# Cross-attention phase: the transposed maxima get a home in the output bank, and the tensor and vector engine steps are reordered

A Trainium2 kernel in raw Bass, reviewed for correctness before it was run.

## The reference

~~~python
import numpy as np
import jax
import jax.numpy as jnp
def _softmax(x, axis=-1):
    return jax.nn.softmax(x, axis=axis)
def _gelu(x):
    return jax.nn.gelu(x, approximate=True)
def _silu(x):
    return jax.nn.silu(x)
def _sigmoid(x):
    return jax.nn.sigmoid(x)
def _layernorm(x, axis=-1, eps=1e-05):
    m = jnp.mean(x, axis=axis, keepdims=True)
    v = jnp.var(x, axis=axis, keepdims=True)
    return (x - m) / jnp.sqrt(v + eps)
def _scatter_add(tgt, idx, src, axis=0):
    return tgt.at[idx].add(src)
def _segment_sum(src, seg, n):
    return jax.ops.segment_sum(src, seg, n)
kernel_name = 'mk_perceiver_d1_seqx_r4_20f892'
def setup_inputs(seed: int=0):
    np.random.seed(seed)
    _w = jnp.asarray
    def _rec_inputs():
        import jax
        import jax.numpy as jnp
        _rk = jax.random.key(seed)
        x = -0.0002928 + 1 * jax.random.normal(jax.random.fold_in(_rk, 1), (128, 32, 256), jnp.float32)
        _lenS = 32 - jax.random.randint(jax.random.fold_in(_rk, 7), (128,), 0, max(1, 32 // 4) + 1, jnp.int32)
        _lenS2 = 257 - jax.random.randint(jax.random.fold_in(_rk, 8), (128,), 0, max(1, 257 // 4) + 1, jnp.int32)
        _ctx_1024P = jax.random.normal(jax.random.fold_in(_rk, 11), (128, 16, 256), jnp.float32)
        _ctx_1024c = jax.random.dirichlet(jax.random.fold_in(_rk, 511), 0.3 * jnp.ones((16,), jnp.float32), (128, 257))
        _ctx_1024t = jnp.einsum('bsk,bkd->bsd', _ctx_1024c, _ctx_1024P)
        _ctx_1024t = _ctx_1024t * jax.lax.rsqrt(jnp.mean(jnp.square(_ctx_1024t)) + 1e-12) * 0.953939
        ctx_1024 = -1.39393e-06 + 0.999914 * (_ctx_1024t + 0.3 * jax.random.normal(jax.random.fold_in(_rk, 611), (128, 257, 256), jnp.float32))
        return (x, ctx_1024)
    x, ctx_1024 = _rec_inputs()
    def _L0_xattn_setup():
        import jax, jax.numpy as jnp
        import numpy as np
        D_MODEL = 256
        N_HEAD = 16
        D_HEAD = D_MODEL // N_HEAD
        key = jax.random.key(seed)
        ks = jax.random.split(key, 6)
        B, L, M = (2, 512, 512)
        q = jax.random.normal(ks[0], (B, L, D_MODEL), dtype=jnp.float32)
        kv = jax.random.normal(ks[1], (B, L, D_MODEL), dtype=jnp.float32)
        mem = jax.random.normal(ks[2], (B, M, D_MODEL), dtype=jnp.float32)
        s = 1.0 / np.sqrt(D_MODEL)
        w_q = jax.random.normal(ks[3], (D_MODEL, D_MODEL), dtype=jnp.float32) * s
        w_kv = jax.random.normal(ks[4], (D_MODEL, 2 * D_HEAD), dtype=jnp.float32) * s
        w_concat = jax.random.normal(ks[5], (D_MODEL, D_MODEL), dtype=jnp.float32) * s
        return {'q': q, 'kv': kv, 'mem': mem, 'w_q': w_q, 'w_kv': w_kv, 'w_concat': w_concat}
    _L0_xattn_all = _L0_xattn_setup()
    _L0_xattn_in = {k: v for k, v in _L0_xattn_all.items() if k in ('w_q', 'w_kv', 'w_concat')}
    del _L0_xattn_all
    def _L0_attn_setup():
        import jax, jax.numpy as jnp
        import numpy as np
        B, S, HID = (4, 256, 256)
        H = 8
        HD = HID // H
        NQ = 8
        RATIO = 0.5
        FF = 4 * HID
        EPS_COS = 1e-08
        LN_EPS = 1e-05
        def _layernorm(x, g, b):
            m = jnp.mean(x, axis=-1, keepdims=True)
            v = jnp.var(x, axis=-1, keepdims=True)
            return (x - m) * jax.lax.rsqrt(v + LN_EPS) * g + b
        key = jax.random.key(seed)
        ks = jax.random.split(key, 24)
        sc = 0.02
        inp = {'x': jax.random.normal(ks[0], (B, S, HID), jnp.float32), 'Wq': jax.random.normal(ks[1], (H, HID, HD)) * sc, 'bq': jnp.zeros((H, HD)), 'Wk': jax.random.normal(ks[2], (H, HID, HD)) * sc, 'bk': jnp.zeros((H, HD)), 'Wv': jax.random.normal(ks[3], (H, HID, HD)) * sc, 'bv': jnp.zeros((H, HD)), 'Wc2q': jax.random.normal(ks[4], (H, HD, NQ)) * sc, 'bc2q': jnp.zeros((H, NQ)), 'Wo': jax.random.normal(ks[5], (HID, HID)) * sc, 'bo': jnp.zeros((HID,)), 'g1': jnp.ones((HID,)), 'beta1': jnp.zeros((HID,)), 'g2': jnp.ones((HID,)), 'beta2': jnp.zeros((HID,)), 'W1': jax.random.normal(ks[6], (HID, FF)) * sc, 'b1': jnp.zeros((FF,)), 'Wm': jax.random.normal(ks[7], (FF, NQ)) * sc, 'bm': jnp.zeros((NQ,)), 'Wqo': jax.random.normal(ks[8], (NQ, FF)) * sc, 'bqo': jnp.zeros((FF,)), 'W2': jax.random.normal(ks[9], (FF, HID)) * sc, 'b2': jnp.zeros((HID,))}
        return inp
    _L0_attn_all = _L0_attn_setup()
    _L0_attn_in = {k: v for k, v in _L0_attn_all.items() if k in ('Wq', 'bq', 'Wk', 'bk', 'Wv', 'bv', 'Wc2q', 'bc2q', 'Wo', 'bo', 'g1', 'beta1', 'g2', 'beta2', 'W1', 'b1', 'Wm', 'bm', 'Wqo', 'bqo', 'W2', 'b2')}
    del _L0_attn_all
    def _L0_ffn_setup():
        import jax, jax.numpy as jnp
        import numpy as np
        B, S, D = (2, 128, 256)
        E, K, I = (16, 8, 256)
        I_SH = 256
        ROUTE_SCALE = 2.826
        key = jax.random.key(seed)
        ks = jax.random.split(key, 8)
        s = 0.02
        return {'x': jax.random.normal(ks[0], (B, S, D), dtype=jnp.float32), 'gate_w': jax.random.normal(ks[1], (E, D), dtype=jnp.float32) * s, 'expert_bias': jnp.zeros((E,), dtype=jnp.float32), 'w_gate': jax.random.normal(ks[2], (E, I, D), dtype=jnp.float32) * s, 'w_up': jax.random.normal(ks[3], (E, I, D), dtype=jnp.float32) * s, 'w_down': jax.random.normal(ks[4], (E, D, I), dtype=jnp.float32) * s, 'shared_gate_w': jax.random.normal(ks[5], (I_SH, D), dtype=jnp.float32) * s, 'shared_up_w': jax.random.normal(ks[6], (I_SH, D), dtype=jnp.float32) * s, 'shared_down_w': jax.random.normal(ks[7], (D, I_SH), dtype=jnp.float32) * s}
    _L0_ffn_all = _L0_ffn_setup()
    _L0_ffn_in = {k: v for k, v in _L0_ffn_all.items() if k in ('gate_w', 'expert_bias', 'w_gate', 'w_up', 'w_down', 'shared_gate_w', 'shared_up_w', 'shared_down_w')}
    del _L0_ffn_all
    return {'x': x, 'ctx_1024': ctx_1024, 'L0_xattn_w_q': _L0_xattn_in['w_q'], 'L0_xattn_w_kv': _L0_xattn_in['w_kv'], 'L0_xattn_w_concat': _L0_xattn_in['w_concat'], 'L0_attn_Wq': _L0_attn_in['Wq'], 'L0_attn_bq': _L0_attn_in['bq'], 'L0_attn_Wk': _L0_attn_in['Wk'], 'L0_attn_bk': _L0_attn_in['bk'], 'L0_attn_Wv': _L0_attn_in['Wv'], 'L0_attn_bv': _L0_attn_in['bv'], 'L0_attn_Wc2q': _L0_attn_in['Wc2q'], 'L0_attn_bc2q': _L0_attn_in['bc2q'], 'L0_attn_Wo': _L0_attn_in['Wo'], 'L0_attn_bo': _L0_attn_in['bo'], 'L0_attn_g1': _L0_attn_in['g1'], 'L0_attn_beta1': _L0_attn_in['beta1'], 'L0_attn_g2': _L0_attn_in['g2'], 'L0_attn_beta2': _L0_attn_in['beta2'], 'L0_attn_W1': _L0_attn_in['W1'], 'L0_attn_b1': _L0_attn_in['b1'], 'L0_attn_Wm': _L0_attn_in['Wm'], 'L0_attn_bm': _L0_attn_in['bm'], 'L0_attn_Wqo': _L0_attn_in['Wqo'], 'L0_attn_bqo': _L0_attn_in['bqo'], 'L0_attn_W2': _L0_attn_in['W2'], 'L0_attn_b2': _L0_attn_in['b2'], 'L0_ffn_gate_w': _L0_ffn_in['gate_w'], 'L0_ffn_expert_bias': _L0_ffn_in['expert_bias'], 'L0_ffn_w_gate': _L0_ffn_in['w_gate'], 'L0_ffn_w_up': _L0_ffn_in['w_up'], 'L0_ffn_w_down': _L0_ffn_in['w_down'], 'L0_ffn_shared_gate_w': _L0_ffn_in['shared_gate_w'], 'L0_ffn_shared_up_w': _L0_ffn_in['shared_up_w'], 'L0_ffn_shared_down_w': _L0_ffn_in['shared_down_w']}
def reference(x, ctx_1024, L0_xattn_w_q, L0_xattn_w_kv, L0_xattn_w_concat, L0_attn_Wq, L0_attn_bq, L0_attn_Wk, L0_attn_bk, L0_attn_Wv, L0_attn_bv, L0_attn_Wc2q, L0_attn_bc2q, L0_attn_Wo, L0_attn_bo, L0_attn_g1, L0_attn_beta1, L0_attn_g2, L0_attn_beta2, L0_attn_W1, L0_attn_b1, L0_attn_Wm, L0_attn_bm, L0_attn_Wqo, L0_attn_bqo, L0_attn_W2, L0_attn_b2, L0_ffn_gate_w, L0_ffn_expert_bias, L0_ffn_w_gate, L0_ffn_w_up, L0_ffn_w_down, L0_ffn_shared_gate_w, L0_ffn_shared_up_w, L0_ffn_shared_down_w):
    import jax
    import jax.numpy as jnp
    def _L0_xattn_ref(q, kv, mem, w_q, w_kv, w_concat):
        import jax, jax.numpy as jnp
        import numpy as np
        D_MODEL = 256
        N_HEAD = 16
        D_HEAD = D_MODEL // N_HEAD
        B, L, D = q.shape
        c = jnp.concatenate([mem, kv], axis=1)
        qh = (q @ w_q).reshape(B, L, N_HEAD, D_HEAD).transpose(0, 2, 1, 3)
        kvp = c @ w_kv
        k, v = (kvp[..., :D_HEAD], kvp[..., D_HEAD:])
        attn_score = jnp.einsum('bhid,bjd->bhij', qh, k) / np.sqrt(D_HEAD)
        attn_prob = jax.nn.softmax(attn_score, axis=-1)
        out = jnp.einsum('bhij,bjd->bhid', attn_prob, v)
        out = out.transpose(0, 2, 1, 3).reshape(B, L, D)
        return out @ w_concat
    def _L0_attn_ref(x, Wq, bq, Wk, bk, Wv, bv, Wc2q, bc2q, Wo, bo, g1, beta1, g2, beta2, W1, b1, Wm, bm, Wqo, bqo, W2, b2):
        import jax, jax.numpy as jnp
        import numpy as np
        B, S, HID = (4, 256, 256)
        H = 8
        HD = HID // H
        NQ = 8
        RATIO = 0.5
        FF = 4 * HID
        EPS_COS = 1e-08
        LN_EPS = 1e-05
        def _layernorm(x, g, b):
            m = jnp.mean(x, axis=-1, keepdims=True)
            v = jnp.var(x, axis=-1, keepdims=True)
            return (x - m) * jax.lax.rsqrt(v + LN_EPS) * g + b
        Q = jnp.einsum('bsh,nhd->bnsd', x, Wq) + bq[None, :, None, :]
        K = jnp.einsum('bsh,nhd->bnsd', x, Wk) + bk[None, :, None, :]
        V = jnp.einsum('bsh,nhd->bnsd', x, Wv) + bv[None, :, None, :]
        qq = jnp.einsum('bnsd,ndq->bnsq', Q, Wc2q) + bc2q[None, :, None, :]
        kq = jnp.einsum('bnsd,ndq->bnsq', K, Wc2q) + bc2q[None, :, None, :]
        qn = jnp.linalg.norm(qq, axis=-1)
        kn = jnp.linalg.norm(kq, axis=-1)
        dots = jnp.einsum('bnsq,bntq->bnst', qq, kq)
        fid = dots / jnp.maximum(qn[..., :, None] * kn[..., None, :], EPS_COS)
        qw = fid * (1.0 + 0.1 * jnp.sin(fid * jnp.pi))
        cw = jnp.einsum('bnsd,bntd->bnst', Q, K) / np.sqrt(HD).astype(np.float32)
        aw = RATIO * qw + (1.0 - RATIO) * cw
        probs = jax.nn.softmax(aw, axis=-1)
        heads = jnp.einsum('bnst,bntd->bnsd', probs, V)
        attn = heads.transpose(0, 2, 1, 3).reshape(x.shape[0], x.shape[1], HID)
        attn = attn @ Wo + bo
        x1 = _layernorm(x + attn, g1, beta1)
        h = x1 @ W1 + b1
        qm = h @ Wm + bm
        qe = jnp.tanh(qm) * jnp.cos(qm * (jnp.pi / 4))
        ha = qe @ Wqo + bqo
        ff = ha @ W2 + b2
        out = _layernorm(x1 + ff, g2, beta2)
        return out
    def _L0_ffn_ref(x, gate_w, expert_bias, w_gate, w_up, w_down, shared_gate_w, shared_up_w, shared_down_w):
        import jax, jax.numpy as jnp
        import numpy as np
        B, S, D = (2, 128, 256)
        E, K, I = (16, 8, 256)
        I_SH = 256
        ROUTE_SCALE = 2.826
        gates = jnp.einsum('bsd,ed->bse', x, gate_w)
        scores = jax.nn.sigmoid(gates.astype(jnp.float32))
        sel_scores = scores + expert_bias
        _, inds = jax.lax.top_k(sel_scores, K)
        selected = jnp.take_along_axis(scores, inds, axis=-1)
        selected = selected / selected.sum(axis=-1, keepdims=True)
        selected = selected * ROUTE_SCALE
        onehot = jax.nn.one_hot(inds, E, dtype=selected.dtype)
        combine = jnp.einsum('bske,bsk->bse', onehot, selected)
        hg = jnp.einsum('bsd,eid->bsei', x, w_gate)
        hu = jnp.einsum('bsd,eid->bsei', x, w_up)
        h = jax.nn.silu(hg) * hu
        ye = jnp.einsum('bsei,edi->bsed', h, w_down)
        y = jnp.einsum('bsed,bse->bsd', ye, combine).astype(x.dtype)
        g = jnp.einsum('bsd,id->bsi', x, shared_gate_w)
        u = jnp.einsum('bsd,id->bsi', x, shared_up_w)
        y = y + jnp.einsum('bsi,di->bsd', jax.nn.silu(g) * u, shared_down_w)
        return y
    x = x + _L0_xattn_ref(_layernorm(x, axis=-1), ctx_1024, ctx_1024, L0_xattn_w_q, L0_xattn_w_kv, L0_xattn_w_concat)
    x = x + _L0_attn_ref(_layernorm(x, axis=-1), L0_attn_Wq, L0_attn_bq, L0_attn_Wk, L0_attn_bk, L0_attn_Wv, L0_attn_bv, L0_attn_Wc2q, L0_attn_bc2q, L0_attn_Wo, L0_attn_bo, L0_attn_g1, L0_attn_beta1, L0_attn_g2, L0_attn_beta2, L0_attn_W1, L0_attn_b1, L0_attn_Wm, L0_attn_bm, L0_attn_Wqo, L0_attn_bqo, L0_attn_W2, L0_attn_b2)
    x = x + _L0_ffn_ref(_layernorm(x, axis=-1), L0_ffn_gate_w, L0_ffn_expert_bias, L0_ffn_w_gate, L0_ffn_w_up, L0_ffn_w_down, L0_ffn_shared_gate_w, L0_ffn_shared_up_w, L0_ffn_shared_down_w)
    return x
_drawn_inputs = setup_inputs
def setup_inputs(seed=0):
    import zlib
    import numpy as np
    out = dict(_drawn_inputs(seed))
    spreads = {'L0_attn_bq': (0.0, 0.8),
     'L0_attn_bk': (0.0, 0.8),
     'L0_attn_bv': (0.0, 0.525),
     'L0_attn_bc2q': (0.0, 0.8),
     'L0_attn_bo': (0.0, 0.1),
     'L0_attn_g1': (1.0, 0.2),
     'L0_attn_beta1': (0.0, 0.1),
     'L0_attn_g2': (1.0, 0.2),
     'L0_attn_beta2': (0.0, 0.1),
     'L0_attn_b1': (0.0, 0.8),
     'L0_attn_bm': (0.0, 0.8),
     'L0_attn_bqo': (0.0, 0.285),
     'L0_attn_b2': (0.0, 0.1),
     'L0_ffn_expert_bias': (0.0, 0.8)}
    factors = {'L0_attn_Wq': 8.0,
     'L0_attn_Wk': 8.0,
     'L0_attn_Wc2q': 8.0,
     'L0_attn_W1': 8.0,
     'L0_attn_Wm': 8.0,
     'L0_attn_Wqo': 8.0,
     'L0_ffn_gate_w': 8.0,
     'L0_ffn_w_gate': 7.174,
     'L0_ffn_w_up': 7.086,
     'L0_ffn_w_down': 7.096,
     'L0_ffn_shared_gate_w': 6.817,
     'L0_ffn_shared_up_w': 6.363,
     'L0_ffn_shared_down_w': 6.366}
    for name, (base, spread) in spreads.items():
        noise = np.random.default_rng([zlib.crc32(name.encode()), seed]).standard_normal(out[name].shape)
        drawn = base * np.exp(spread * noise) if base else spread * noise
        out[name] = jnp.asarray(drawn.astype(out[name].dtype))
    for name, factor in factors.items():
        out[name] = (out[name] * factor).astype(out[name].dtype)
    return out
~~~

## The kernel before

This version passed the check below.

Parts that the change does not touch are left out, as marked.

~~~python
from contextlib import ExitStack
import concourse.bass as bass
from concourse import mybir
F32 = mybir.dt.float32
F32R = mybir.dt.float32r
BF16 = mybir.dt.bfloat16
ALU = mybir.AluOpType
ACT = mybir.ActivationFunctionType
AX = mybir.AxisListType.X
P = 128
B, S, D = 128, 32, 256
FF = 1024
KEYS = 257
NT = B * S
GB = P // S
G = B // GB
KT = D // P
SH, SD, NQ = 8, 32, 8
XH, XD = 16, 16
LN_EPS = 1e-5
PI = 3.14159265
RATIO = 0.5
EPS_COS = 1e-8
NE = 16
ROUTE_SCALE = 2.826
STRUCK = -1e30
TILE = 512
TILES = NT // TILE
STOP = 0
SLOT = XD
MAXROW = 7 * SLOT
K_PART_OF_SLOT = (0, 0, 0, 1, 1, 1, 2)
class Pair:
# ... lines 34 to 43 left out
    def span(self, size):
# ... lines 45 to 47 left out
        return bass.ds(self.n * (2 * size) + self.p * size, size)
def over_groups(eng, step, tail=None):
    last = G // 2 - 1
    step(Pair(0, 0), None, Pair(0, 1))
    step(Pair(0, 1), Pair(0, 0), Pair(1, 0))
    with eng.Fori(1, last) as n:
        step(Pair(n, 0), Pair(n - 1, 1), Pair(n, 1))
        step(Pair(n, 1), Pair(n, 0), Pair(n + 1, 0))
    step(Pair(last, 0), Pair(last - 1, 1), Pair(last, 1))
    step(Pair(last, 1), Pair(last, 0), None)
    if tail:
        tail(Pair(last, 1))
def semaphores(nc, ctx):
    used = []
    def sem(name):
        used.append(ctx.enter_context(nc.semaphore(name)))
        return used[-1]
    def clear():
        numbers = sorted(h.num for h in used)
        with nc.Block() as block:
            @block.sync
            def _(sp):
                first = numbers[0]
                for here, after in zip(numbers, numbers[1:] + [None]):
                    if after != here + 1:
                        sp.sem_clear(range(first, here + 1))
                        first = after
    ctx.callback(clear)
    return sem
def phase_keys(nc, t, w, x, ctx_t):
    with ExitStack() as ctx:
        sb = lambda name, shape, dt=F32: ctx.enter_context(nc.sbuf_tensor(name, shape, dt))
        pb = lambda name, shape, dt=F32: ctx.enter_context(nc.psum_tensor(name, shape, dt))
# ... lines 81 to 111 left out
        LOADS = 11
        with nc.Block() as block:
            @block.sync
            def _(sp):
                for dst, src in ((wkv, w["wkv"]), (wq, w["wq"]), (sel_f, w["sel"]), (t["ident"], w["ident"]),
# ... lines 117 to 119 left out
                    sp.dma_start(dst[:] if hasattr(dst, "ap") and not isinstance(dst, bass.AP) else dst, src).then_inc(w_in, 16)
                def step(g, prev, after):
                    if not g.first():
                        sp.wait_ge(s["kv_sum"], g.count(less=2))
# ... lines 124 to 129 left out
            def _(pe):
# ... lines 131 to 173 left out
                pe.wait_ge(consts, 2)
                def step(g, prev, after):
                    project(g)
                    turn_x(g)
                    if prev:
                        spread_keys(prev)
                        turn_values(prev)
                    queries(g)
                def tail(g):
# ... lines 183 to 186 left out
            def _(act):
# ... lines 188 to 206 left out
                def queries_out(g):
                    act.wait_ge(s["q_sum"], g.count())
                    nc.scalar.mul(t["q_all"][:, g.span(1), :].rearrange("p a n -> p (a n)"), q_ps[:, 0:D], float(XD) ** -0.5)\
                        .then_inc(s["q_out"], 1)
                def step(g, prev, after):
                    copies(g)
                    if prev:
                        keys_out(prev)
                    queries_out(g)
                over_groups(act, step, keys_out)
            @block.gpsimd
            def _(pool):
                pool.wait_ge(w_in, 16 * LOADS)
                def step(g, prev, after):
                    pool.wait_ge(s["aggr"], g.count())
                    nc.gpsimd.tensor_tensor(var_eps[:, g.p, :], mean_var[:, g.p, 1:2], t["eps"][:, 0:1], ALU.add).then_inc(s["eps_added"], 1)
# ... lines 223 to 228 left out
            def _(dve):
# ... lines 230 to 238 left out
                def split(g):
# ... lines 240 to 243 left out
                    if not g.first():
                        dve.wait_ge(s["val_turned"], g.count(less=2))
                    nc.vector.tensor_scalar(last_kv[:, g.p, :], t["ident"][:], kv[:, g.p, KEYS - 1:KEYS], None, ALU.mult)\
                        .then_inc(s["last_spread"], 1)
                    dve.wait_ge(s["kv_hi"], g.count())
                    nc.vector.tensor_tensor(kv_low[:, g.p, :], kv[:, g.p, :], kv_parts[:, g.p, 0, :], ALU.subtract).then_inc(s["kv_rest"], 1)
                    dve.wait_ge(s["kv_rest"], g.count())
                    nc.vector.tensor_copy(kv_parts[:, g.p, 1, :], kv_low[:, g.p, :]).then_inc(s["kv_mid"], 1)
                    dve.wait_ge(s["kv_mid"], g.count())
                    nc.vector.tensor_tensor(kv_parts[:, g.p, 2, :], kv_low[:, g.p, :], kv_parts[:, g.p, 1, :], ALU.subtract)\
                        .then_inc(s["kv_lo"], 1)
                def normalise(g):
                    dve.wait_ge(s["rstd_out"], g.count())
                    if not g.first():
                        dve.wait_ge(s["xn_turned"], g.count(less=2))
                    nc.vector.tensor_scalar(xn[:, g.p, :], x_sb[:, g.p, :], mean_var[:, g.p, 0:1], rstd[:, g.p, :],
                                            ALU.subtract, ALU.mult).then_inc(s["xn_out"], 1)
                def values_out(g):
                    dve.wait_ge(s["val_turned"], g.count())
                    v_new = val_ps[:, 0:3].rearrange("p c (b r) -> p c b r", b=GB)
                    nc.vector.tensor_copy(t["v_all"][:, 0:2, g.span(GB), 0:XD], v_new[:, 0:2, :, XD:]).then_inc(s["val_out"], 1)
                    nc.vector.tensor_copy(t["v_all"][:, 2, g.span(GB), 0:XD], v_new[:, 2, :, XD:]).then_inc(s["last_out"], 1)
                def step(g, prev, after):
                    stats_of(g)
                    normalise(g)
                    split(g)
                    if prev:
                        values_out(prev)
                over_groups(dve, step, values_out)
def phase_cross(nc, t):
    with ExitStack() as ctx:
        sb = lambda name, shape, dt=F32: ctx.enter_context(nc.sbuf_tensor(name, shape, dt))
        pb = lambda name, shape, dt=F32: ctx.enter_context(nc.psum_tensor(name, shape, dt))
        sem = semaphores(nc, ctx)
        ident_b = sb("ident_b", [P, P], BF16)
        zero = sb("zero", [P, 1])
        pause = sb("pause_b", [P, 4])
        q_wide = sb("q_wide", [P, 2, XH, 8, SLOT], BF16)
        q_now = sb("q_now", [P, XH, SLOT])
        q_rest = sb("q_rest", [P, XH, SLOT])
        q_stack = sb("q_stack", [P, 2, GB, XH, S], BF16)
        v_now = sb("v_now", [P, 2, 3, GB, 2 * XD])
        k_last = sb("k_last", [P, 2, GB], BF16)
        top = sb("top", [P, 2, GB, 4])
        top_rest = sb("top_rest", [P, GB, 4])
        top_wide = sb("top_wide", [P, 2, P], BF16)
        top_parts = top_wide[:, :, 0:12 * GB].rearrange("p a (b c k) -> p a b c k", b=GB, c=3)
        top_rows = sb("top_rows", [12 * GB, 2, P], BF16)
        probs = sb("probs", [P, 2, GB, 2, 512])
        probs_last = sb("probs_last", [P, 2, 512])
        heads = sb("heads", [P, XH, 2 * XD])
        inv_sum = sb("inv_sum", [P, XH])
        s_ps = pb("s_ps", [P, 2, 2, 512])
        t_ps = pb("t_ps", [P, 2, 512])
        o_ps = pb("o_ps", [P, 512])
        m_ps = pb("m_ps", [P, 1024], BF16)
        top_in = [sem(f"top_in{p}") for p in range(2)]
        s = {n: sem(n + "_b") for n in (
            "consts", "q_copied", "wide_hi", "wide_rest", "wide_mid", "wide_lo", "wide_out", "v_copied", "k_copied", "paused",
            "turned0", "turned1", "stack_out0", "stack_out1", "s_sum0", "s_sum1", "top_out0", "top_out1",
            "top_hi", "top_rest", "top_mid", "top_lo", "top_turned", "top_row_out",
            "t_sum0", "t_sum1", "exp0", "exp1", "o_sum", "heads_turned", "inv_out", "attn_out")}
        with nc.Block() as block:
            @block.sync
            def _(sp):
                def step(g, prev, after):
                    sp.wait_ge(s["top_row_out"], g.count())
                    for b in range(GB):
                        sp.dma_start(q_stack[MAXROW:MAXROW + 3, g.p, b].rearrange("p h t -> p (h t)"),
                                     top_rows[12 * b:12 * (b + 1), g.p, :]).then_inc(top_in[g.p], 16)
                over_groups(sp, step)
            @block.gpsimd
            def _(pool):
                nc.gpsimd.memset(zero[:], 0.0).then_inc(s["consts"], 1)
                nc.gpsimd.memset(q_wide[:, :, :, 7, :], 0.0).then_inc(s["consts"], 1)
                pool.wait_ge(s["consts"], 4)
                def pause_for(i):
                    nc.gpsimd.tensor_tensor(pause[:, i:i + 1], zero[:], zero[:], ALU.add).then_inc(s["paused"], 1)
                def widen(g):
                    wide = q_wide[:, g.p]
                    none = zero[:, 0:1].unsqueeze(2).broadcast_to([P, XH, SLOT])
                    if not g.first():
                        pool.wait_ge(s["turned1"], g.count(less=2))
                    if not g.is_zero():
                        pool.wait_ge(s["wide_out"], g.count(per=2, less=2))
                    pause_for(0)
                    nc.gpsimd.tensor_copy(q_now[:].rearrange("p h d -> p (h d)"), t["q_all"][:, g.span(1), :].rearrange("p a n -> p (a n)"))\
                        .then_inc(s["q_copied"], 1)
                    pool.wait_ge(s["q_copied"], g.count())
                    nc.gpsimd.tensor_tensor(wide[:, :, 0, :], q_now[:], none, ALU.add).then_inc(s["wide_hi"], 1)
                    pool.wait_ge(s["wide_hi"], g.count())
                    nc.gpsimd.tensor_tensor(q_rest[:], q_now[:], wide[:, :, 0, :], ALU.subtract).then_inc(s["wide_rest"], 1)
                    pool.wait_ge(s["wide_rest"], g.count())
                    nc.gpsimd.tensor_tensor(wide[:, :, 1, :], q_rest[:], none, ALU.add).then_inc(s["wide_mid"], 1)
                    pool.wait_ge(s["wide_mid"], g.count())
                    nc.gpsimd.tensor_tensor(wide[:, :, 2, :], q_rest[:], wide[:, :, 1, :], ALU.subtract).then_inc(s["wide_lo"], 1)
                    pool.wait_ge(s["wide_lo"], g.count())
                    pause_for(1)
                    nc.gpsimd.tensor_copy(wide[:, :, 3:6, :].rearrange("p h a d -> p h (a d)"),
                                          wide[:, :, 0:3, :].rearrange("p h a d -> p h (a d)")).then_inc(s["wide_out"], 1)
                    nc.gpsimd.tensor_copy(wide[:, :, 6, :], wide[:, :, 0, :]).then_inc(s["wide_out"], 1)
                def stage(g):
                    if not g.first():
                        pool.wait_ge(s["o_sum"], g.count(less=2))
                        pause_for(2 + g.p)
                    nc.gpsimd.tensor_copy(v_now[:, g.p].rearrange("p c b r -> p c (b r)"),
                                          t["v_all"][:, :, g.span(GB), :].rearrange("p c b r -> p c (b r)")).then_inc(s["v_copied"], 1)
                    nc.gpsimd.tensor_copy(k_last[:, g.p, :], t["k_all"][:, g.span(GB), KEYS - 1]).then_inc(s["k_copied"], 1)
                def step(g, prev, after):
                    widen(g)
                    if prev:
                        stage(prev)
                over_groups(pool, step, stage)
            @block.tensor
            def _(pe):
                pe.wait_ge(s["consts"], 4)
                def turn_queries(g, r):
                    pe.wait_ge(s["wide_out"], g.count(per=2))
                    if r == 1:
                        pe.wait_ge(s["stack_out0"], g.count())
                    elif not g.is_zero():
                        pe.wait_ge(s["top_row_out"], g.count(less=1))
                    for h in range(8):
                        mm = nc.tensor.transpose(m_ps[:, P * h:P * (h + 1)], q_wide[:, g.p, 8 * r + h].rearrange("p a d -> p (a d)"), ident_b[:])
                    mm.then_inc(s[f"turned{r}"], 1)
                def scores(g, b):
                    if b == 0:
                        pe.wait_ge(s["stack_out0"], g.count())
                        pe.wait_ge(s["stack_out1"], g.count())
                    for half in range(2):
                        if not (g.is_zero() and b == 0):
                            pe.wait_ge(s[f"top_out{half}"], g.count(per=GB, less=GB - b))
                        for i in range(2):
                            blk = 2 * half + i
                            mm = nc.tensor.matmul(s_ps[:, half, i, 0:KEYS], q_stack[:, g.p, b, 4 * blk:4 * blk + 4, :].rearrange("p h t -> p (h t)"),
                                                  t["k_all"][:, at(g, b), 0:KEYS], start=True, stop=True)
                        mm.then_inc(s[f"s_sum{half}"], 1)
                def at(g, b):
                    return GB * g.p + b if isinstance(g.n, int) and g.n == 0 else \
                        (GB * (2 * g.n + g.p) + b if isinstance(g.n, int) else g.n * (2 * GB) + (GB * g.p + b))
                def scores_t(g, b):
                    if b == 0:
                        pe.wait_ge(top_in[g.p], g.turn(16 * GB))
                    for c in range(2):
                        if not (g.is_zero() and b == 0):
                            pe.wait_ge(s[f"exp{c}"], g.count(per=GB + 1 - c, less=GB + 1 - c - b))
                        nc.tensor.matmul(t_ps[:, c, :], t["k_all"][:, at(g, b), P * c:P * (c + 1)],
                                         q_stack[:, g.p, b].rearrange("p h t -> p (h t)"), start=True, stop=True).then_inc(s[f"t_sum{c}"], 1)
                def scores_last(g):
                    pe.wait_ge(s["k_copied"], g.count())
                    pe.wait_ge(s["exp0"], g.count(per=GB + 1, less=1))
                    for b in range(GB):
                        mm = nc.tensor.matmul(t_ps[32 * b:32 * b + 1, 0, :], k_last[:, g.p, b:b + 1],
                                              q_stack[:, g.p, b].rearrange("p h t -> p (h t)"), start=True, stop=True)
                    mm.then_inc(s["t_sum0"], 1)
                def turn_top(g):
                    pe.wait_ge(s["top_lo"], g.count())
                    pe.wait_ge(s["stack_out1"], g.count())
                    nc.tensor.transpose(m_ps[:, 0:P], top_wide[:, g.p, :], ident_b[:])\
                        .then_inc(s["top_turned"], 1)
                def weigh(g):
                    pe.wait_ge(s["v_copied"], g.count())
                    if not g.is_zero():
                        pe.wait_ge(s["heads_turned"], g.count(less=1))
                    pe.wait_ge(s["exp1"], g.count(per=GB))
                    pe.wait_ge(s["exp0"], g.count(per=GB + 1))
                    for c in range(3):
                        for b in range(GB):
                            p_now = probs[:, g.p, b, c, :] if c < 2 else probs_last[:, g.p, :]
                            mm = nc.tensor.matmul(o_ps[32 * b:32 * b + 32, :], v_now[:, g.p, c, b, :], p_now, start=(c == 0), stop=(c == 2))
                    mm.then_inc(s["o_sum"], 1)
                turn_queries(Pair(0, 0), 0)
                turn_queries(Pair(0, 0), 1)
                def step(g, prev, after):
                    for b in range(GB):
                        scores(g, b)
                        if prev:
                            scores_t(prev, b)
                    if prev:
                        scores_last(prev)
                    turn_top(g)
                    if after:
                        turn_queries(after, 0)
                    if prev:
                        weigh(prev)
                    if after:
                        turn_queries(after, 1)
                def tail(g):
                    for b in range(GB):
                        scores_t(g, b)
                    scores_last(g)
                    weigh(g)
                over_groups(pe, step, tail)
            @block.scalar
            def _(act):
                def stack(g):
                    act.wait_ge(s["turned0"], g.count())
                    if not g.first():
                        act.wait_ge(s["t_sum0"], g.count(per=GB + 1, less=2 * (GB + 1)))
                    nc.scalar.copy(q_stack[:, g.p, :, 0:8, :].rearrange("p b h t -> p h b t"), m_ps[:].rearrange("p (h b t) -> p h b t", h=8, b=GB)).then_inc(s["stack_out0"], 1)
                def exps(g):
                    for b in range(GB):
                        for c in range(2):
                            act.wait_ge(s[f"t_sum{c}"], g.count(per=GB + 1 - c, less=GB - c - b))
                            if b == 0 and c == 0 and not g.first():
                                act.wait_ge(s["o_sum"], g.count(less=2))
                            nc.scalar.activation(probs[:, g.p, b, c, :], t_ps[:, c, :], ACT.Exp).then_inc(s[f"exp{c}"], 1)
                    act.wait_ge(s["t_sum0"], g.count(per=GB + 1))
                    nc.scalar.activation(probs_last[:, g.p, :], t_ps[:, 0, :], ACT.Exp).then_inc(s["exp0"], 1)
                stack(Pair(0, 0))
                def step(g, prev, after):
                    if prev:
                        exps(prev)
                    if after:
                        stack(after)
                over_groups(act, step, exps)
            @block.vector
            def _(dve):
                nc.vector.tensor_copy(ident_b[:], t["ident"][:]).then_inc(s["consts"], 1)
                nc.vector.memset(top_wide[:, :, 12 * GB:], 0.0).then_inc(s["consts"], 1)
                def stack(g):
                    dve.wait_ge(s["turned1"], g.count())
                    if not g.first():
                        dve.wait_ge(s["t_sum0"], g.count(per=GB + 1, less=2 * (GB + 1)))
                    nc.vector.tensor_copy(q_stack[:, g.p, :, 8:16, :].rearrange("p b h t -> p h b t"), m_ps[:].rearrange("p (h b t) -> p h b t", h=8, b=GB)).then_inc(s["stack_out1"], 1)
                def maxima(g):
                    for b in range(GB):
                        for half in range(2):
                            dve.wait_ge(s[f"s_sum{half}"], g.count(per=GB, less=GB - 1 - b))
                            nc.vector.tensor_reduce(top[:, g.p, b, 2 * half:2 * half + 2], s_ps[:, half, :, 0:KEYS], AX, ALU.max)\
                                .then_inc(s[f"top_out{half}"], 1)
                    for half in range(2):
                        dve.wait_ge(s[f"top_out{half}"], g.count(per=GB))
                    nc.vector.tensor_scalar(top_parts[:, g.p, :, 0, :], top[:, g.p], -1.0, None, ALU.mult).then_inc(s["top_hi"], 1)
                    dve.wait_ge(s["top_hi"], g.count())
                    nc.vector.scalar_tensor_tensor(top_rest[:], top[:, g.p], -1.0, top_parts[:, g.p, :, 0, :], ALU.mult, ALU.subtract)\
                        .then_inc(s["top_rest"], 1)
                    dve.wait_ge(s["top_rest"], g.count())
                    nc.vector.tensor_copy(top_parts[:, g.p, :, 1, :], top_rest[:]).then_inc(s["top_mid"], 1)
                    dve.wait_ge(s["top_mid"], g.count())
                    nc.vector.tensor_tensor(top_parts[:, g.p, :, 2, :], top_rest[:], top_parts[:, g.p, :, 1, :], ALU.subtract)\
                        .then_inc(s["top_lo"], 1)
                def rows_out(g):
                    dve.wait_ge(s["top_turned"], g.count())
                    if not g.first():
                        dve.wait_ge(top_in[g.p], g.turn(16 * GB) - 16 * GB)
                    nc.vector.tensor_copy(top_rows[:, g.p, :], m_ps[0:12 * GB, 0:P]).then_inc(s["top_row_out"], 1)
                def normalise(g):
                    dve.wait_ge(s["o_sum"], g.count())
                    if not g.is_zero():
                        dve.wait_ge(s["attn_out"], g.count(less=1))
                    nc.vector.transpose(heads[:].rearrange("p h r -> p (h r)"), o_ps[:]).then_inc(s["heads_turned"], 1)
                    dve.wait_ge(s["heads_turned"], g.count())
                    nc.vector.reciprocal(inv_sum[:], heads[:, :, XD]).then_inc(s["inv_out"], 1)
                    dve.wait_ge(s["inv_out"], g.count())
                    nc.vector.tensor_tensor(t["q_all"][:, g.span(1), :].rearrange("p a (h d) -> p (a h) d", d=XD), heads[:, :, 0:XD],
                                            inv_sum[:].unsqueeze(2).broadcast_to([P, XH, XD]), ALU.mult).then_inc(s["attn_out"], 1)
                stack(Pair(0, 0))
                def step(g, prev, after):
                    maxima(g)
                    rows_out(g)
                    if prev:
                        normalise(prev)
                    if after:
                        stack(after)
                over_groups(dve, step, normalise)
def line(eng, *stages):
    deepest = max(lag for lag, _ in stages)
    start = 2 * ((deepest + 3) // 2)
    for i in range(start):
        for lag, step in stages:
            if i >= lag:
                step(Pair((i - lag) // 2, (i - lag) % 2))
    with eng.Fori(start // 2, G // 2) as n:
        for p in range(2):
            for lag, step in stages:
                step(Pair(n - (lag - p + 1) // 2, (p - lag) % 2))
    for i in range(G, G + deepest):
        for lag, step in stages:
            if i - lag < G:
                step(Pair((i - lag) // 2, (i - lag) % 2))
def bank(pb, name, dt=F32):
    return pb(name, [P, 2048 // (2 if dt == BF16 else 4)], dt)
def phase_project(nc, t, w, x, x1_dram):
    with ExitStack() as ctx:
        sb = lambda name, shape, dt=F32: ctx.enter_context(nc.sbuf_tensor(name, shape, dt))
        pb = lambda name, shape, dt=F32: ctx.enter_context(nc.psum_tensor(name, shape, dt))
        sem = semaphores(nc, ctx)
        loads = {n: sb(n + "_c", list(w[n].shape)) for n in ("w_concat", "wq_self", "wk_self", "wv_self", "w_c2q", "sum8",
                                                             "b_qk", "b_c2q", "bv", "bo")}
        zero = sb("zero_c", [P, 1])
        pause = sb("pause_c", [P, 4])
        x_sb = sb("x_c", [P, 2, D])
        an = sb("an", [P, 2, D])
        an_t = sb("an_t", [P, 2, D])
        x1 = sb("x1", [P, 2, D])
        stats = sb("stats_c", [P, 2, 6])
        mean_var = sb("mean_var_c", [P, 2, 2])
        var_eps = sb("var_eps_c", [P, 2, 1])
        rstd = sb("rstd_c", [P, 2, 1])
        pause_v = sb("pause_cv", [P, 2])
        a = sb("a", [P, 2, D])
        a_bo = sb("a_bo", [P, 2, D])
        a_t = sb("a_t", [P, 2, D])
        squares = sb("squares", [64, 2, D])
        norms = sb("norms", [P, 2, D])
        an_ps = bank(pb, "an_ps")
        x1_ps = bank(pb, "x1_ps")
        a_ps = bank(pb, "a_ps")
        qk_ps = bank(pb, "qk_ps")
        v_ps = bank(pb, "v_ps")
        c2q_ps = bank(pb, "c2q_ps")
        sum_ps = bank(pb, "sum_ps")
        w_in = sem("w_in_c")
        x_in = [sem(f"x_in_c{p}") for p in range(2)]
        x1_stored = [sem(f"x1_stored{p}") for p in range(2)]
# ... lines 560 to 563 left out
        with nc.Block() as block:
# ... lines 565 to 689 left out
            def _(dve):
# ... lines 691 to 714 left out
                def inverse(g):
                    dve.wait_ge(s["norm_out"], g.count())
                    nc.vector.tensor_scalar(norms[64:128, g.p, :], norms[64:128, g.p, :], 1e-30, None, ALU.max).then_inc(s["norm_safe"], 1)
                    dve.wait_ge(s["norm_safe"], g.count())
                    nc.vector.reciprocal(t["qkr_all"][64:128, g.span(1), :].rearrange("p a n -> p (a n)"), norms[64:128, g.p, :])\
# ... lines 720 to 723 left out
def phase_weights(nc, t):
    with ExitStack() as ctx:
        sb = lambda name, shape, dt=F32: ctx.enter_context(nc.sbuf_tensor(name, shape, dt))
        pb = lambda name, shape, dt=F32: ctx.enter_context(nc.psum_tensor(name, shape, dt))
# ... lines 728 to 747 left out
        with nc.Block() as block:
# ... lines 749 to 800 left out
            def _(dve):
# ... lines 802 to 813 left out
                def fidelity(g):
                    dve.wait_ge(s["inv_sum"], g.count())
                    dve.wait_ge(s["dots_sum"], g.count())
                    if not g.first():
                        dve.wait_ge(s["curved_out"], g.count(less=2))
                        dve.wait_ge(s["base_out"], g.count(less=2))
                    nc.vector.tensor_scalar(safe[:, g.p], inv_ps[g.p][:, 0:D], 1.0 / EPS_COS, None, ALU.min).then_inc(s["safe_out"], 1)
                    dve.wait_ge(s["safe_out"], g.count())
                    nc.vector.tensor_tensor(fid[:, g.p], safe[:, g.p], dots_ps[g.p][:, 0:D], ALU.mult).then_inc(s["fid_out"], 1)
# ... lines 823 to 831 left out
def phase_heads(nc, t, w):
    with ExitStack() as ctx:
        sb = lambda name, shape, dt=F32: ctx.enter_context(nc.sbuf_tensor(name, shape, dt))
        pb = lambda name, shape, dt=F32: ctx.enter_context(nc.psum_tensor(name, shape, dt))
# ... lines 836 to 869 left out
        FC = w["wm"].shape[1]
        with nc.Block() as block:
# ... lines 872 to 908 left out
            def _(pe):
# ... lines 910 to 918 left out
                mm.then_inc(s["folded"], 1)
                def weigh(g):
                    pe.wait_ge(s["v_in"], g.count())
                    pe.wait_ge(s["blocks_out"], g.count(per=GB))
# ... lines 923 to 942 left out
                def qubits(g):
# ... lines 944 to 950 left out
                    mm.then_inc(s["qm_sum"], 1)
                line(pe, (2, weigh), (3, output), (5, turn), (6, qubits))
            @block.scalar
            def _(act):
# ... lines 955 to 1025 left out
def phase_qubits(nc, t):
    with ExitStack() as ctx:
        sb = lambda name, shape, dt=F32: ctx.enter_context(nc.sbuf_tensor(name, shape, dt))
# ... lines 1029 to 1037 left out
        ROUND = 1.5 * 2.0 ** 23
        with nc.Block() as block:
            @block.vector
            def _(dve):
# ... lines 1042 to 1044 left out
                nc.vector.memset(t["qe_all"][:, :, NQ:NQ + 1], 1.0).then_inc(done_v, 1)
                nc.vector.tensor_scalar(whole[:], turns[:], ROUND, None, ALU.add).then_inc(done_v, 1)
                dve.wait_ge(done_v, 4)
                nc.vector.tensor_scalar(part[:], whole[:], ROUND, None, ALU.subtract).then_inc(done_v, 1)
                dve.wait_ge(done_v, 5)
                nc.vector.tensor_tensor(angle[:], turns[:], part[:], ALU.subtract).then_inc(done_v, 1)
# ... lines 1051 to 1060 left out
def phase_route(nc, t, w, x1_dram, x2_dram, comb_dram):
    with ExitStack() as ctx:
        sb = lambda name, shape, dt=F32: ctx.enter_context(nc.sbuf_tensor(name, shape, dt))
        pb = lambda name, shape, dt=F32: ctx.enter_context(nc.psum_tensor(name, shape, dt))
# ... lines 1065 to 1105 left out
        with nc.Block() as block:
# ... lines 1107 to 1212 left out
            def _(dve):
# ... lines 1214 to 1254 left out
                def route(g):
# ... lines 1256 to 1265 left out
                    dve.wait_ge(s["struck_out"], g.count())
                    nc.vector.tensor_scalar(chosen[:, g.p], struck[:, g.p], STRUCK, None, ALU.is_equal).then_inc(s["chosen_out"], 1)
                    dve.wait_ge(s["chosen_out"], g.count())
                    nc.vector.tensor_tensor(kept[:, g.p], chosen[:, g.p], score[:, g.p], ALU.mult).then_inc(s["kept_out"], 1)
# ... lines 1270 to 1280 left out
def phase_experts(nc, t, w, comb_dram):
    with ExitStack() as ctx:
        sb = lambda name, shape, dt=F32: ctx.enter_context(nc.sbuf_tensor(name, shape, dt))
        pb = lambda name, shape, dt=F32: ctx.enter_context(nc.psum_tensor(name, shape, dt))
# ... lines 1285 to 1301 left out
        UNITS = 2 * TILES
        class Unit:
# ... lines 1304 to 1317 left out
            def span(self):
                if isinstance(self.n, int):
                    return slice((2 * self.n + self.tp) * TILE, (2 * self.n + self.tp + 1) * TILE)
                return bass.ds(self.n * (2 * TILE) + self.tp * TILE, TILE)
        def over_experts(eng, tiles, between=None):
            def expert(e, ep, last=False):
                tiles(e, ep, 0)
# ... lines 1325 to 1335 left out
        UNIT_ORDER = [(tp, half) for tp in range(2) for half in range(2)]
        with nc.Block() as block:
# ... lines 1338 to 1364 left out
            def _(pe):
# ... lines 1366 to 1386 left out
                def tiles(e, ep, n):
                    for j, (tp, half) in enumerate(UNIT_ORDER):
                        hidden(Unit(e, ep, n, tp, half))
                        if j:
                            down(Unit(e, ep, n, *UNIT_ORDER[j - 1]))
                        elif not (isinstance(n, int) and n == 0):
                            down(Unit(e, ep, n - 1, 1, 1))
                        elif not (isinstance(e, int) and e == 0):
                            down(Unit(e - 1, 1 - ep, TILES // 2 - 1, 1, 1))
                over_experts(pe, tiles)
# ... lines 1397 to 1421 left out
            def _(dve):
# ... lines 1423 to 1429 left out
                def tiles(e, ep, n):
                    for tp, half in UNIT_ORDER:
# ... lines 1432 to 1443 left out
                        if (tp, half) == (0, 0):
                            if not (isinstance(n, int) and n == 0):
                                add(Unit(e, ep, n - 1, 1, 1))
                            elif not (isinstance(e, int) and e == 0):
                                add(Unit(e - 1, 1 - ep, TILES // 2 - 1, 1, 1))
                def add(u):
# ... lines 1450 to 1456 left out
def phase_output(nc, t, x2_dram, out):
    with ExitStack() as ctx:
        sb = lambda name, shape, dt=F32: ctx.enter_context(nc.sbuf_tensor(name, shape, dt))
        pb = lambda name, shape, dt=F32: ctx.enter_context(nc.psum_tensor(name, shape, dt))
# ... lines 1461 to 1509 left out
def build(nc, x, ctx_t, w, out, dumps=None):
    x1_dram = nc.dram_tensor("x1_scratch", (NT, D), F32, kind="Internal").ap()
    x2_dram = nc.dram_tensor("x2_scratch", (NT, D), F32, kind="Internal").ap()
    comb_dram = nc.dram_tensor("comb_scratch", (NE, NT), F32, kind="Internal").ap()
    with ExitStack() as ctx:
        sb = lambda name, shape, dt=F32: ctx.enter_context(nc.sbuf_tensor(name, shape, dt))
# ... lines 1516 to 1525 left out
        with ExitStack() as cross:
            t["k_all"] = cross.enter_context(nc.sbuf_tensor("k_all", [P, B, KEYS + 1], BF16))
            t["v_all"] = cross.enter_context(nc.sbuf_tensor("v_all", [P, 3, B, 2 * XD], F32))
# ... lines 1529 to 1538 left out
        with ExitStack() as own:
            for n in ("kt_all", "vs_all"):
                t[n] = own.enter_context(nc.sbuf_tensor(n, [P, G, D], F32))
            with ExitStack() as queries:
                for n in ("qt_all", "qkr_all"):
                    t[n] = queries.enter_context(nc.sbuf_tensor(n, [P, G, D], F32))
# ... lines 1545 to 1562 left out
def constants():
# ... lines 1564 to 1577 left out
    sum8 = np.tile(np.kron(np.eye(SH, dtype=np.float32), np.ones((NQ, NQ), np.float32)), (1, 2))
    mask4 = np.kron(np.eye(4, dtype=np.float32), np.ones((SD, 1), np.float32))
    mask8 = np.kron(np.eye(SH, dtype=np.float32), np.ones((NQ, 1), np.float32))
    return {"mask4": mask4, "mask8": np.concatenate([mask8, mask8 / NQ]), "sum8": sum8, "ident": ident, "sel": sel, "ones_bias": ones_bias, "last_sel": last_sel, "last_ones": last_ones,
            "half": np.full((P, 1), -0.5, np.float32), "eps": np.full((P, 1), LN_EPS, np.float32), "last_ones_all": np.tile(last_ones, (1, G, 1))}
def layouts(inp):
# ... lines 1584 to 1590 left out
    for i, n in enumerate(("gate", "up", "down")):
        both = np.concatenate([a[f"L0_ffn_shared_{n}_w"][None], a[f"L0_ffn_w_{n}"]])
        experts[:, :, i] = both.transpose(0, 2, 1).reshape(NE + 1, KT, P, D).transpose(0, 2, 1, 3)
    wqo = np.zeros((FF, P), np.float32)
# ... lines 1595 to 1621 left out
def kernel(**inputs):
# ... lines 1623 to 1628 left out
    w = {n: nc.dram_tensor("in_" + n, v.shape, mybir.dt.from_np(v.dtype), kind="ExternalInput").ap() for n, v in arrays.items()}
    out = nc.dram_tensor("out", (NT, D), F32, kind="ExternalOutput").ap()
# ... lines 1631 to 1634 left out
~~~

## The change

The negated row maxima are transposed into the first 64 fp32 columns of `o_ps`, viewed as bf16, so `m_ps` serves only the query transposes. With `m_ps` free, the first half of the next group's queries can be turned before the last-key scores, and the second half before the weighted sum. The vector engine then stacks those queries before it normalises the previous group. The aim is to shorten the chain through the one bank that maxima and queries used to share.

~~~diff
--- before.py
+++ after.py
@@ -296,8 +296,9 @@
         s_ps = pb("s_ps", [P, 2, 2, 512])
         t_ps = pb("t_ps", [P, 2, 512])
         o_ps = pb("o_ps", [P, 512])
         m_ps = pb("m_ps", [P, 1024], BF16)
+        top_ps = o_ps[:, 0:P // 2].bitcast(BF16)
         top_in = [sem(f"top_in{p}") for p in range(2)]
         s = {n: sem(n + "_b") for n in (
             "consts", "q_copied", "wide_hi", "wide_rest", "wide_mid", "wide_lo", "wide_out", "v_copied", "k_copied", "paused",
             "turned0", "turned1", "stack_out0", "stack_out1", "s_sum0", "s_sum1", "top_out0", "top_out1",
@@ -361,9 +362,9 @@
                     pe.wait_ge(s["wide_out"], g.count(per=2))
                     if r == 1:
                         pe.wait_ge(s["stack_out0"], g.count())
                     elif not g.is_zero():
-                        pe.wait_ge(s["top_row_out"], g.count(less=1))
+                        pe.wait_ge(s["stack_out1"], g.count(less=1))
                     for h in range(8):
                         mm = nc.tensor.transpose(m_ps[:, P * h:P * (h + 1)], q_wide[:, g.p, 8 * r + h].rearrange("p a d -> p (a d)"), ident_b[:])
                     mm.then_inc(s[f"turned{r}"], 1)
                 def scores(g, b):
@@ -397,12 +398,17 @@
                                               q_stack[:, g.p, b].rearrange("p h t -> p (h t)"), start=True, stop=True)
                     mm.then_inc(s["t_sum0"], 1)
                 def turn_top(g):
                     pe.wait_ge(s["top_lo"], g.count())
-                    pe.wait_ge(s["stack_out1"], g.count())
-                    nc.tensor.transpose(m_ps[:, 0:P], top_wide[:, g.p, :], ident_b[:])\
+                    if not g.first():
+                        pe.wait_ge(s["heads_turned"], g.count(less=2))
+                    elif g.p == 1:
+                        pe.wait_ge(s["top_row_out"], 1)
+                    nc.tensor.transpose(top_ps, top_wide[:, g.p, :], ident_b[:])\
                         .then_inc(s["top_turned"], 1)
-                def weigh(g):
+                def weigh(g, maxima_of=None):
+                    if maxima_of:
+                        pe.wait_ge(s["top_row_out"], maxima_of.count())
                     pe.wait_ge(s["v_copied"], g.count())
                     if not g.is_zero():
                         pe.wait_ge(s["heads_turned"], g.count(less=1))
                     pe.wait_ge(s["exp1"], g.count(per=GB))
@@ -418,17 +424,17 @@
                     for b in range(GB):
                         scores(g, b)
                         if prev:
                             scores_t(prev, b)
+                    if after:
+                        turn_queries(after, 0)
                     if prev:
                         scores_last(prev)
                     turn_top(g)
                     if after:
-                        turn_queries(after, 0)
+                        turn_queries(after, 1)
                     if prev:
-                        weigh(prev)
-                    if after:
-                        turn_queries(after, 1)
+                        weigh(prev, g)
                 def tail(g):
                     for b in range(GB):
                         scores_t(g, b)
                     scores_last(g)
@@ -486,9 +492,9 @@
                 def rows_out(g):
                     dve.wait_ge(s["top_turned"], g.count())
                     if not g.first():
                         dve.wait_ge(top_in[g.p], g.turn(16 * GB) - 16 * GB)
-                    nc.vector.tensor_copy(top_rows[:, g.p, :], m_ps[0:12 * GB, 0:P]).then_inc(s["top_row_out"], 1)
+                    nc.vector.tensor_copy(top_rows[:, g.p, :], top_ps[0:12 * GB, :]).then_inc(s["top_row_out"], 1)
                 def normalise(g):
                     dve.wait_ge(s["o_sum"], g.count())
                     if not g.is_zero():
                         dve.wait_ge(s["attn_out"], g.count(less=1))
@@ -501,12 +507,12 @@
                 stack(Pair(0, 0))
                 def step(g, prev, after):
                     maxima(g)
                     rows_out(g)
+                    if after:
+                        stack(after)
                     if prev:
                         normalise(prev)
-                    if after:
-                        stack(after)
                 over_groups(dve, step, normalise)
 def line(eng, *stages):
     deepest = max(lag for lag, _ in stages)
     start = 2 * ((deepest + 3) // 2)
~~~

## The check

The check is the build for the chip, then a run in the instruction-level simulator with its race detector on. The run must end, and the outputs must be finite and agree with the reference within bounds. The ways it can end:

A. it passes
B. a data race: two accesses to the same memory (SBUF, PSUM or DRAM) that nothing orders, a PSUM bank conflict among them
C. a semaphore race: a wait that different increments can meet, or an increment or clear that is not ordered with a wait and can change what the wait sees
D. deadlock or hang: instructions wait on each other for ever, whether the build finds the cycle, the simulator stops, or the run times out
E. NaN or inf turns up in an output or on the way
F. wrong values: finite, but they differ from the reference by more than the check allows
G. a read of memory that was never written or still holds another tile's data, or an access out of bounds
H. the build refuses the kernel: no space, an operand or instruction that the hardware rules do not allow, or a check of the builder such as low-precision accumulation
I. the chip stops the program with an error

## The review, before the run

Below, i is the group of the current step. `count(per, less)` is read as `per*(i+1) - less`, which fits every existing use, and `first()` as n == 0.

**`o_ps` / `top_ps`, the shared bank (most risk).** The tensor engine writes it in `turn_top(i)` and then in `weigh(i-1)`. The vector engine reads it in `rows_out(i)` and `normalise(i-1)`.
- `turn_top(0)` has no earlier user.
- `turn_top(1)` waits for `top_row_out` >= 1, so the first maxima have been read.
- From i = 2, `turn_top(i)` waits for `heads_turned` >= i-1. That is the read of `weigh(i-2)`, the bank's last occupant. In the loop at n = 1, p = 0 the value is 1, which is correct.
- `weigh(i-1, i)` waits for `top_row_out` >= i+1, so the maxima of group i are out before the overwrite.
- The tail's `weigh` passes no `maxima_of`. `weigh(30, 31)` already waited for 32, and no `turn_top` follows it.

The bank is therefore never written and read together.

**Written bits.** The Trainium skill's PSUM page says a 2-byte transpose clears the bank's bits and never accumulates. Every `turn_top` precedes the whole c loop of `weigh`. That loop's c = 0 matmuls start fresh, one 32-partition quadrant per b. No partial sum is open when the bits are cleared.

**`m_ps`.** `turn_queries(j, 0)` now waits for `stack_out1` >= j, the vector read of group j-1. `turn_queries(j, 1)` waits for `stack_out0` >= j+1. No other writer or reader is left, so dropping the `top_row_out` wait is sound.

**Dropped `stack_out1` wait in `turn_top`.** `scores(g, 0)` already waits for both stack semaphores. `top_lo` also follows the maxima of those scores.

**`q_stack`.** The DMA into rows 112 to 114 follows `top_row_out`, which follows all scores of the group. Restacking group i+1 waits for `t_sum0` >= 5i, meaning `scores_last(i-1)` is done. Those scores had waited for `top_in`. The earlier vector `stack` does not weaken this.

**Progress through step i.**
- Tensor order: scores, `turn_queries(i+1, 0)`, `scores_last(i-1)`, `turn_top(i)`, `turn_queries(i+1, 1)`, `weigh(i-1)`.
- The first turn needs `wide_out(i+1)`. Its pool predecessors need only `turned1(i-1)` and `o_sum(i-3)`, both from earlier steps.
- The second turn needs scalar `stack(i+1)`, which follows `exps(i-1)`. That needs `scores_last(i-1)`, already issued.
- Vector order: maxima, `rows_out(i)`, `stack(i+1)`, `normalise(i-1)`. `stack` needs the second turn, and `normalise` needs `weigh`, in the same order as the tensor engine produces them.
- `weigh` needs `rows_out(i)`, which precedes that `stack`.
- Swapping only one engine would have closed a cycle; both were swapped.

**Ends.** Step 0 has no `prev`: scalar `stack(1)` and vector `stack(1)` need `turned0` and `turned1` >= 2, and both turns are issued. Step 31 has no `after`. The tail needs `heads_turned` >= 31, which vector step 31 gives through `normalise(30)`.

**Other buffers.**
- `top_wide` is rewritten only after `rows_out` has waited for `top_turned`.
- `top_rows` still waits for its DMA of two groups ago.
- `q_wide` is reused after `turned1(i-2)`, and r = 1 is still the later of the two turns.
- `heads` is still guarded by `attn_out`.

**Semaphores.** Each semaphore whose waits changed has one incrementing engine and only rises. Wait values in the loop are of forms already used.

**Shapes and numerics.** 64 fp32 columns are 256 bytes, or 128 bf16 elements, which matches the transpose of `top_wide[:, g.p, :]`. Input and output are both bf16, the run is contiguous and 4-byte aligned, and all 128 partitions are written before rows 0 to 47 are read. The values are the same bits as before.

**Least trust.** `o_ps[:, 0:P // 2].bitcast(BF16)` must double the last dimension. No shown line uses a bitcast between element sizes. If it kept 64 columns, the build would stop at the transpose's shape. This rests on the library, not on the kernel's logic.

Chances: A 86%, B 4%, C 1%, D 2%, E 1%, F 2%, G 1%, H 3%, I 0%.

Forecast: A

## The result

The version passed the check.

## Which parts matter

Each of these was run through the same check:

- the change without its part at lines 365 to 365 (from `pe.wait_ge(s["top_row_out"], g.count(less=1))`) of the kernel before: deadlocked ("DeadlockException: Deadlock detected! / simulate(): machine quiescent with 43 timeline(s) still parked — deadlock: /   core 0 I-1068: parked on DeviceAcquire { device: Engine { engine: PE, component: WAIT_STAGE }, role: OTHER, parts: DeviceParts { mask: 65535, mode: 0 } }")
- the change without its part at lines 401 to 404 (from `pe.wait_ge(s["stack_out1"], g.count())`) of the kernel before: was refused by the build ("AssertionError: assertion failed: bass.cur_block.is_none() /   line 1632, in kernel: build(nc, w.pop("x"), w.pop("ctx_t"), w, out) /   line 1533, in build: phase_cross(nc, t)")
- the change without its part at lines 490 to 508 (from `nc.vector.tensor_copy(top_rows[:, g.p, :], m_ps[0:12 * GB, 0:P]).then_`) of the kernel before: failed with a data race ("PsumBankConflict: PSUM bank conflict (core 0): DVE READ(m_ps) and the earlier Activation READ(m_ps) both use PSUM bank 7, partitions 0-31, and nothing orders them: the earlier instruction is Activation instruction #162 and engine DVE is only synchronized with Activation instructions through #161. Two engines may not access one 2048-byte PSUM bank within the same 32-partition quadrant at the same time, reads included and whether or not their bytes overlap (here partitions 0-127 on Activation and 0-47 on DVE): the bank is one single-ported RAM per partitio")

## Why

The change moves the transposed maxima out of `m_ps` into `o_ps` through `top_ps`, and reorders two engines around that. Groups are numbered i below. Two of the three runs bear on the logic.

**`m_ps` now holds only queries.** In the new tensor order `turn_queries(after, 0)` stands before `turn_top(g)`.
- The run that kept `pe.wait_ge(s["top_row_out"], g.count(less=1))` deadlocked.
- In step 0, `turn_queries` for group 1 would wait for `top_row_out` >= 1. That increment comes from the vector engine's `rows_out` of group 0.
- `rows_out` waits for `top_turned` >= 1, which `turn_top` of group 0 raises. That call stands later in the tensor engine's own code, so the engine waits for itself through the vector engine.
- The tool text shows the tensor engine parked at its wait stage and names no semaphore, so the semaphore comes from the code.

The replacement wait on `stack_out1` asks for an increment that `scores` of the previous group already required at b == 0. Removing the old wait is what frees the order.

**The maxima must be read from `o_ps`.** The run without lines 490 to 508 restored both the `m_ps` read in `rows_out` and the old vector step. It failed with a PSUM bank conflict between "DVE READ(m_ps)" and "Activation READ(m_ps)".
- The vector read covers partitions 0-47, which is `12 * GB` rows, so it is `rows_out`.
- The scalar read covers all 128 partitions, and the scalar engine's only `m_ps` read is `stack`.
- With the first half turned early, scalar `stack(after)` can run while `rows_out(g)` runs. In the full change they read different banks.

The conflict explains itself by the source operand alone. The run does not show whether the vector reorder was needed.

**`o_ps` has two occupants.** `turn_top(i)` writes it, `rows_out(i)` reads it, `weigh(i-1)` overwrites it, and `normalise(i-1)` reads that.
- Before `weigh`, `pe.wait_ge(s["top_row_out"], maxima_of.count())` asks for i+1. None of the other waits in `weigh` reaches `rows_out(i)`. Without this line the tensor engine could write the bank during the vector read (not run).
- Before `turn_top(i)`, for i from 2, `heads_turned` >= i-1 says that the result of `weigh(i-2)` has been read. `top_lo` of group i already follows that read in vector order, because `normalise` waits for `heads_turned` itself. This wait looks like a second guard (not run).
- `turn_top(1)` waits for `top_row_out` >= 1.

**No open sum is lost.** The Trainium skill's PSUM page says that a 2-byte transpose clears the bank's written bits and overwrites. All of `turn_top` precedes the c loop of `weigh`, and c == 0 uses `start=True` on each quadrant. A transpose placed between c == 0 and c == 2 would have dropped partial sums (not run).

**Shape.** 64 fp32 columns become 128 bf16 elements. The build and the values accepted `top_ps`.

**Not settled.** The run without lines 401 to 404 says nothing about the waits there. It restored `def weigh(g):` while `step` still calls `weigh(prev, g)`, a call that cannot succeed. The printed assertion about an open block fits the `clear` callback opening a block during unwinding, but no run shows that. No run removed a single `o_ps` wait. The run without lines 490 to 508 kept the new tensor order with the old vector step, but it also restored the `m_ps` read, so no run swapped one engine's step with the rest of the change kept.

## On a chip

The simulator follows the written bits and the bank ordering, but no chip run is shown of a bf16 transpose and fp32 sums taking turns in one bank. The Trainium skill's PSUM page supports it for trn2: such a transpose writes aligned pairs, never accumulates and clears the bank's bits. Whether the reorder saves time is not shown at all.

## The review in hindsight

The forecast was right. The deciding step was the walk over `o_ps`, which gave numbers to the waits before the tensor engine's writes, above all "`weigh(i-1, i)` waits for `top_row_out` >= i+1". The doubt about the bitcast was closed by the build.

One sentence is wrong: "Swapping only one engine would have closed a cycle; both were swapped." No dependence was traced for it.
- With only the tensor engine swapped, the vector engine waits in `normalise(i-1)` for `weigh(i-1)`. Neither `weigh` nor the second turn before it needs vector `stack(i+1)`.
- With only the vector engine swapped, `stack(i+1)` waits for the second turn. From the vector engine, `weigh(i-1)` before that turn needs `heads_turned` of group i-2, from the previous vector step, and `top_row_out` of group i, whose `rows_out(i)` stands before `stack(i+1)`.

Neither order closes a loop. The review also did not notice that some new waits repeat an order that `scores` or vector program order already gives.

## What to carry to other kernels

When a call moves earlier on one engine, look for a wait in it whose increment depends on a call that now stands later on the same engine: here the old `top_row_out` wait deadlocked. When a PSUM buffer moves to another bank, move its reader as well, because a reader left behind takes other data, and even two reads from different engines in one bank and quadrant conflict when nothing orders them. When a run with a part left out breaks a call's signature, it tells nothing about the waits in that part.
